# A change to a kernel

A Trainium2 kernel in raw Bass. Each change is traced through the code before it is run; then its result is given, and at the end why.

## The inputs

From the reference program:

~~~python
kernel_name = 'mk_seq_preln_d2_jaxref_r8_cc8c81'
~~~

The reference program's inputs, by name, type and shape:

~~~text
L0_attn_x: float32 [8, 512, 128]
L0_attn_qkv_w: float32 [128, 384]
L0_attn_qkv_b: float32 [384]
L0_attn_qn_scale: float32 [8]
L0_attn_qn_bias: float32 [8]
L0_attn_kn_scale: float32 [8]
L0_attn_kn_bias: float32 [8]
L0_attn_ttt_gate: float32 [128, 512]
L0_attn_ttt_val: float32 [128, 512]
L0_attn_ttt_proj: float32 [512, 128]
L0_attn_proj_w: float32 [128, 128]
L0_attn_proj_b: float32 [128]
L0_ffn_centroids: float32 [8, 128]
L0_ffn_ln_g: float32 [8, 128]
L0_ffn_ln_b: float32 [8, 128]
L0_ffn_w1: float32 [8, 512, 128]
L0_ffn_b1: float32 [8, 512]
L0_ffn_w2: float32 [8, 128, 512]
L0_ffn_b2: float32 [8, 128]
L1_attn_Wq: float32 [8, 8]
L1_attn_Wk: float32 [8, 8]
L1_attn_Wv: float32 [8, 8]
L1_ffn_integration_weight: float32 [128]
L1_ffn_mu: float32 [128]
L1_ffn_router_w1: float32 [128, 32]
L1_ffn_router_b1: float32 [32]
L1_ffn_router_w2: float32 [32, 8]
L1_ffn_router_b2: float32 [8]
L1_ffn_halt_w1: float32 [128, 32]
L1_ffn_halt_b1: float32 [32]
L1_ffn_halt_w2: float32 [32, 1]
L1_ffn_halt_b2: float32 [1]
L1_ffn_expert_w1: float32 [8, 256, 64]
L1_ffn_expert_b1: float32 [8, 64]
L1_ffn_expert_w2: float32 [8, 64, 384]
L1_ffn_expert_b2: float32 [8, 384]
L1_ffn_shared_w1: float32 [256, 64]
L1_ffn_shared_b1: float32 [64]
L1_ffn_shared_w2: float32 [64, 384]
L1_ffn_shared_b2: float32 [384]
L1_ffn_shared_weight: float32 []
L1_ffn_refine_w1: float32 [128, 256]
L1_ffn_refine_b1: float32 [256]
L1_ffn_refine_w2: float32 [256, 128]
L1_ffn_refine_b2: float32 [128]
~~~

## The kernel

This version passes the check below. Parts that the changes do not touch are left out, as marked.

~~~python
from contextlib import ExitStack
import concourse.bass as bass
import numpy as np
from concourse import mybir
FP32 = mybir.dt.float32
BF16 = mybir.dt.bfloat16
F32R = mybir.dt.float32r
I32 = mybir.dt.int32
U32 = mybir.dt.uint32
ALU = mybir.AluOpType
ACT = mybir.ActivationFunctionType
AXX = mybir.AxisListType.X
P = 128
SEQS, SEQ = 8, 512
TOKENS = SEQS * SEQ
TILES = TOKENS // P
# ... lines 17 to 42 left out
def constant_columns():
    row = np.arange(P)[:, None]
    col = np.arange(P)[None, :]
    sel = np.zeros((P, 2 * PAIRS, P))
# ... lines 47 to 71 left out
    for name, a in parts.items():
        a = np.asarray(a, np.float32)
        cols[name] = (at, at + a.shape[1])
        at += a.shape[1]
# ... lines 76 to 78 left out
    def __init__(self, eng, sem, base=0):
        self.eng, self.sem, self.base, self.n = eng, sem, base, 0
# ... lines 81 to 103 left out
class Core:
# ... lines 105 to 107 left out
    def sb(self, ctx, name, shape, dt=FP32):
        return ctx.enter_context(self.nc.sbuf_tensor(name, shape, dt))
    def sem(self, name):
        self.sems.append(self.nc.alloc_semaphore(name=name))
        return self.sems[-1]
# ... lines 113 to 120 left out
def spread(ap, n=P):
    return row(ap).to_broadcast([n, ap.shape[0]])
# ... lines 123 to 125 left out
def load_phase(k):
# ... lines 127 to 129 left out
    with nc.Block() as block:
# ... lines 131 to 137 left out
        def _(dve):
            dve.memset(k.act_scratch[:, :], 1.0)
            dve.memset(k.zeros[:, :], 0.0).then_inc(ready, 1)
# ... lines 141 to 148 left out
def statistics_phase(k, name, mean, rstd, st, src=None):
# ... lines 150 to 152 left out
    n = mean.shape[1]
# ... lines 154 to 409 left out
def gradient_phase(k, name):
    nc = k.nc
    m = {n: k.sem(f"{name}_{n}") for n in (
# ... lines 413 to 415 left out
        "dgate_added", "table_ready")}
    G_BANK, V_BANK, HT_BANK, R_BANK, DH_BANK, PROJ_BANK, VAL_BANK, GATE_BANK = k.bank
    LAST = TILES - 1
    with ExitStack() as ctx:
        def sb(n, shape, dt=FP32):
            return k.sb(ctx, f"{name}_{n}", shape, dt)
        def two(n, shape, dt=FP32):
            return [sb(f"{n}{a}", shape, dt) for a in range(2)]
# ... lines 424 to 443 left out
        with nc.Block() as block:
# ... lines 445 to 463 left out
            def _(pe):
# ... lines 465 to 512 left out
                for b in (PROJ_BANK, VAL_BANK, GATE_BANK):
                    nc.tensor.matmul(b[:, :], k.zeros[:, 0:P], k.zeros[:, :], start=True, stop=False)
# ... lines 515 to 523 left out
            def _(act):
# ... lines 525 to 545 left out
                nc.scalar.activation(k.act_scratch[:, 1:2], k.act_scratch[:, 0:1], ACT.Sqrt).then_inc(m["table_ready"], 1)
                act.wait_ge(m["table_ready"], 1)
# ... lines 548 to 610 left out
def muon_phase(k, name, next_table):
# ... lines 612 to 618 left out
    m = {n: k.sem(f"{name}_{n}") for n in (
# ... lines 620 to 622 left out
        "step_done", "updated", "I_ready", "table_ready")}
    with ExitStack() as ctx:
# ... lines 625 to 639 left out
        with nc.Block() as block:
# ... lines 641 to 718 left out
            def _(act):
# ... lines 720 to 745 left out
                nc.scalar.activation(k.act_scratch[:, 1:2], k.act_scratch[:, 0:1], next_table).then_inc(m["table_ready"], 1)
                act.wait_ge(m["table_ready"], 1)
# ... lines 748 to 813 left out
def query_phase(k, clear):
# ... lines 815 to 820 left out
    with ExitStack() as ctx:
# ... lines 822 to 831 left out
        with nc.Block() as block:
            @block.sync
            def _(sp):
                sp.dma_start(pw[:, :], d["L0_attn_proj_w"]).then_inc(loaded, 16)
                sp.dma_start(pb[:, :], spread(d["L0_attn_proj_b"])).then_inc(loaded, 16)
                for to in clear:
                    n = to.shape[1] // 2 if to.shape[1] > P else P
                    cells = to.rearrange("(p a) (b c) -> p (a b) c", p=P, c=n)
                    sp.dma_start(cells, k.zeros[:, 0:2 * n].bitcast(FP32).unsqueeze(1).to_broadcast([P, cells.shape[1], n])
# ... lines 841 to 1015 left out
                nc.tensor.matmul(k.bank[4][:, 0:TILES * E], k.c("before"), flat, start=True, stop=True)
# ... lines 1017 to 1060 left out
def sort_phase(k, f):
    nc, d = k.nc, k.dram
    w_loaded, bias_loaded, lnb_ready = k.sem("experts_loaded"), k.sem("b_loaded"), k.sem("lnb_spread")
    scattered, sorted_loaded = k.sem("xl_scattered"), k.sem("sorted_loaded")
# ... lines 1065 to 1068 left out
    with ExitStack() as ctx:
# ... lines 1070 to 1072 left out
        with nc.Block() as block:
            @block.sync
            def _(sp):
# ... lines 1076 to 1082 left out
                sp.wait_ge(scattered, 16 * TILES)
# ... lines 1084 to 1088 left out
            def _(pool):
                for t in range(TILES):
                    pool.indirect_dma_start(out=f.sorted_in, out_offset=bass.IndirectOffsetOnAxis(ap=f.pos[:, t:t + 1], axis=0),
                                            in_=f.xl[:, t, :], in_offset=None).then_inc(scattered, 16)
# ... lines 1093 to 1134 left out
def experts_phase(k, f):
# ... lines 1136 to 1143 left out
    with ExitStack() as ctx:
# ... lines 1145 to 1169 left out
        with nc.Block() as block:
# ... lines 1171 to 1179 left out
            def _(pool):
# ... lines 1181 to 1185 left out
                for t in range(TILES):
                    pool.indirect_dma_start(out=fetched[:, t, :], out_offset=None, in_=f.sorted_out,
                                            in_offset=bass.IndirectOffsetOnAxis(ap=f.pos[:, t:t + 1], axis=0)
# ... lines 1189 to 1421 left out
def route_phase(k, g):
# ... lines 1423 to 1425 left out
    hid_done, hid_ready, log_done, log_copied = k.sem("r_hid_done"), k.sem("r_hid_ready"), k.sem("log_done"), k.sem("log_copied")
# ... lines 1427 to 1437 left out
    with ExitStack() as ctx:
        be = k.sb(ctx, "expert_bias", [E, BIAS])
# ... lines 1440 to 1479 left out
        with nc.Block() as block:
# ... lines 1481 to 1537 left out
            def _(pool):
                @pairs(pool)
                def _(i, a):
# ... lines 1541 to 1544 left out
                    nc.gpsimd.tensor_tensor(tiles_of(g.stage, t)[:, :, 0:P], xc[:, :, :], per_token(k.rstd, t), ALU.mult
# ... lines 1546 to 1563 left out
                xs = g.stage[:, :, P + META:ROW]
                c.link(nc.gpsimd.tensor_tensor(xs, xs, g.rb2[:, :].unsqueeze(1).to_broadcast([P, TILES, P]), ALU.add))
            @block.tensor
            def _(pe):
                pe.wait_ge(loaded, 80)
                def logits(t):
                    pe.wait_ge(hid_ready, t + 1)
# ... lines 1571 to 1575 left out
                for t in range(CHUNKS):
# ... lines 1577 to 1579 left out
                    for j in range(CT):
                        last = nc.tensor.transpose(k.bank[0][:, j * P:(j + 1) * P], g.stage[:, t * CT + j, 0:P], k.ident)
# ... lines 1582 to 1585 left out
                    nc.tensor.matmul(k.bank[1][0:RH, :], w1[:, :], xT[a][:, :], start=True, stop=True
                                     ).then_inc(hid_done, 1)
# ... lines 1588 to 1590 left out
                nc.tensor.matmul(k.bank[4][:, 0:TILES * E], k.c("before"), flat, start=True, stop=True)
# ... lines 1592 to 1594 left out
            def _(act):
# ... lines 1596 to 1598 left out
                def _(i, a):
                    t = i * 2 + a
                    act.wait_ge(xT_done, t + 1)
                    wait(act, hid_done, t - 1)
                    nc.scalar.copy(xT[a][:, :], k.bank[0][:, :]).then_inc(xT_copied, 1)
                    act.wait_ge(hid_done, t + 1)
                    wait(act, log_done, t)
                    nc.scalar.activation(hid[:, :], k.bank[1][0:RH, :], ACT.Gelu, bias=b1[:, 0:1]).then_inc(hid_ready, 1)
# ... lines 1607 to 1610 left out
            def _(dve):
# ... lines 1612 to 1616 left out
                nc.vector.memset(g.stage[:, :, P:P + META], 0.0).then_inc(order, 1)
# ... lines 1618 to 1622 left out
                def _(i):
                    dve.wait_ge(xf_ready, i + 1)
                    xs = tiles_of(g.stage, i)
# ... lines 1626 to 1652 left out
                c.mark(nc.vector.tensor_tensor(ex[:, 0, :], rk[:, 0, :], rk[:, 1, :], ALU.max))
                c.mark(nc.vector.tensor_tensor(ex[:, 1, :], rk[:, 0, :], rk[:, 1, :], ALU.min))
                c.link(nc.vector.tensor_tensor(one[:, :], best[:, 0, :], best[:, 1, :], ALU.add))
                c.mark(nc.vector.tensor_scalar(ex[:, :, :], ex[:, :, :], -1.0, float(E), ALU.mult, ALU.add))
                c.link(nc.vector.reciprocal(one[:, :], one[:, :]))
                c.link(nc.vector.tensor_scalar(bit2[:, :, :], ex[:, :, :], 4.0, None, ALU.is_ge))
                c.link(nc.vector.scalar_tensor_tensor(out=ex[:, :, :], in0=bit2[:, :, :], scalar=-4.0, in1=ex[:, :, :],
                                                      op0=ALU.mult, op1=ALU.add))
                c.link(nc.vector.tensor_scalar(bit1[:, :, :], ex[:, :, :], 2.0, None, ALU.is_ge))
                c.mark(nc.vector.scalar_tensor_tensor(out=pair[:, :, :], in0=bit2[:, :, :], scalar=2.0, in1=bit1[:, :, :],
                                                      op0=ALU.mult, op1=ALU.add))
                c.link(nc.vector.scalar_tensor_tensor(out=low[:, :, :], in0=bit1[:, :, :], scalar=-2.0, in1=ex[:, :, :],
                                                      op0=ALU.mult, op1=ALU.add))
                c.mark(nc.vector.tensor_tensor(same[:, :], pair[:, 0, :], pair[:, 1, :], ALU.is_equal))
                c.mark(nc.vector.tensor_scalar(alt[:, :], pair[:, 0, :], -0.5, 2.5, ALU.mult, ALU.add))
                c.link(nc.vector.tensor_tensor(bit1[:, :, :], bit1[:, :, :], low[:, :, :], ALU.subtract))
                c.mark(mul(nc, alt[:, :], alt[:, :], pair[:, 0, :]))
                c.link(mul(nc, bit1[:, :, :], bit1[:, :, :], same[:, :].unsqueeze(1).to_broadcast([P, 2, TILES])))
                c.mark(nc.vector.scalar_tensor_tensor(out=cls[:, :], in0=pair[:, 1, :], scalar=-1.0, in1=alt[:, :],
                                                      op0=ALU.add, op1=ALU.add))
                c.link(nc.vector.tensor_tensor(low[:, :, :], low[:, :, :], bit1[:, :, :], ALU.add))
                c.link(nc.vector.scalar_tensor_tensor(out=alt[:, :], in0=bit2[:, 0, :], scalar=6.0, in1=cls[:, :],
                                                      op0=ALU.add, op1=ALU.subtract))
                c.link(mul(nc, alt[:, :], alt[:, :], same[:, :]))
                c.link(nc.vector.tensor_tensor(cls[:, :], cls[:, :], alt[:, :], ALU.add))
                c.link(nc.vector.tensor_scalar(cls[:, :], cls[:, :], -1.0, float(E), ALU.mult, ALU.add))
                nc.vector.tensor_tensor(oh[:, :, :], over_e(cls[:, :]), rank8, ALU.is_equal).then_inc(oh_ready, 1)
                c.mark(nc.vector.tensor_scalar(inv[:, :, :], low[:, :, :], -1.0, 1.0, ALU.mult, ALU.add))
                dve.wait_ge(sw_ready, 1)
                c.link(nc.vector.tensor_scalar(sw[:, 1:2], sw[:, 0:1], -1.0, 1.0, ALU.mult, ALU.add))
                c.link(nc.vector.tensor_scalar(one[:, :], one[:, :], sw[:, 1:2], None, ALU.mult))
                c.mark(nc.vector.tensor_scalar(g.weight[:, 2, :], k.c("ones")[:, 0:SORTED], sw[:, 0:1], None, ALU.mult))
                for s in range(2):
                    c.mark(mul(nc, wgt[:, s, :], sel[:, 0, :], best[:, s, :]))
                for s in range(2):
                    c.mark(mul(nc, bit2[:, s, :], sel[:, 1, :], best[:, 1 - s, :]))
                    at = P + 6 * s
                    c.mark(nc.vector.tensor_copy(g.stage[:, :, at:at + 3], inv[:, s, :].unsqueeze(2).to_broadcast([P, TILES, 3])))
                    c.mark(nc.vector.tensor_copy(g.stage[:, :, at + 3:at + 6], low[:, s, :].unsqueeze(2).to_broadcast([P, TILES, 3])))
                c.link(nc.vector.tensor_copy(g.stage[:, :, P + KINDS + 2], k.c("token")))
                c.link(nc.vector.tensor_tensor(wgt[:, :, :], wgt[:, :, :], bit2[:, :, :], ALU.add))
                for s in range(2):
                    c.mark(mul(nc, g.stage[:, :, P + KINDS + s], wgt[:, s, :], one[:, :]))
                dve.wait_ge(count_done, 1)
                tot_ps = k.bank[5][:, 0:TILES * E].rearrange("p (t e) -> p e t", e=E)
                pre_ps = k.bank[4][:, 0:TILES * E].rearrange("p (t e) -> p t e", e=E)
                c.link(nc.vector.tensor_copy(total[:, :, :], tot_ps))
                def flat(t):
                    return t[:, :, :].rearrange("p e t -> p (e t)")
                c.link(nc.vector.tensor_tensor_scan(flat(incl), k.c("starts"), flat(total), 0.0, ALU.mult, ALU.add))
                c.mark(nc.vector.tensor_tensor(total[:, :, :], incl[:, :, :], total[:, :, :], ALU.subtract))
                c.link(nc.vector.tensor_tensor(cmp[:, :, :], incl[:, :, TILES - 1:TILES].to_broadcast([P, E, TILES]),
                                               k.c("tilestart").unsqueeze(1).to_broadcast([P, E, TILES]), ALU.is_gt))
                c.link(nc.vector.tensor_reduce(ntile[:, :], cmp[:, :, :], AXX, ALU.add))
                c.link(nc.vector.tensor_tensor_scan(ends[:, :], k.c("ones")[:, 0:E], ntile[:, :], 0.0, ALU.mult, ALU.add))
                c.link(nc.vector.tensor_tensor(firsts[:, :], ends[:, :], ntile[:, :], ALU.subtract))
                c.link(nc.vector.tensor_scalar(firsts[:, :], firsts[:, :], float(P), None, ALU.mult))
                c.link(nc.vector.tensor_tensor(total[:, :, :], total[:, :, :],
                                               firsts[:, :].unsqueeze(2).to_broadcast([P, E, TILES]), ALU.add))
                c.link(nc.vector.tensor_tensor(key[:, :, :], pre_ps, total[:, :, :].rearrange("p e t -> p t e"), ALU.add))
                c.link(mul(nc, key[:, :, :], key[:, :, :], oh[:, :, :]))
                c.link(nc.vector.tensor_reduce(pos[:, :], key[:, :, :], AXX, ALU.add))
                c.link(nc.vector.tensor_copy(g.pos[:, :], pos[:, :]))
                slots = k.c("slot").unsqueeze(2).to_broadcast([P, SORTED, E - 1])
                c.link(nc.vector.tensor_tensor(scmp[:, :, 0:E - 1], slots,
                                               ends[:, 0:E - 1].unsqueeze(1).to_broadcast([P, SORTED, E - 1]), ALU.is_ge))
                c.link(nc.vector.tensor_reduce(scls[:, :], scmp[:, :, 0:E - 1], AXX, ALU.add))
                c.link(nc.vector.tensor_scalar(scls[:, :], scls[:, :], -1.0, float(E), ALU.mult, ALU.add))
                c.link(nc.vector.tensor_tensor(scmp[:, :, :], scls[:, :].unsqueeze(2).to_broadcast([P, SORTED, E]),
                                               k.c("rank8").unsqueeze(1).to_broadcast([P, SORTED, E]), ALU.is_equal))
                for s in range(2):
                    c.link(mul(nc, sgrp[:, :, :], scmp[:, :, :],
                               k.c(f"group{s}").unsqueeze(1).to_broadcast([P, SORTED, E])))
                    c.link(nc.vector.tensor_reduce(sg[:, :, s], sgrp[:, :, :], AXX, ALU.add))
                c.link(nc.vector.tensor_copy(g.group[:, :, :], sg[:, :, :]))
                dve.wait_ge(xr_ready, CHUNKS)
def dynamics_phase(k, g, out):
    nc = k.nc
    ROUNDS = SORTED // (2 * CT)
    STEPS = [(it, u) for it in range(2) for u in range(2)]
# ... lines 1733 to 1743 stand in the diff
    rows = out.rearrange("s t c -> (s t) c")
    z_use, h_use = {}, {}
    def use(table, *key):
        table[key] = len(table)
    def refined_in(i, n):
        return (i - 1, n) if n < 2 and i > 0 else None
    def behind(i, n):
        return (i, n - 1) if n else (i - 1, 3)
    def prepared_in(i, n):
        return (i + 1) * 2 + n - 2 if n >= 2 and i < LAST else None
    for c in range(2):
        use(z_use, "kind", c)
        use(z_use, "x", c)
    for i in range(ROUNDS):
        for n, (it, u) in enumerate(STEPS):
            use(h_use, i, n, 0)
            use(h_use, i, n, 1)
            if refined_in(i, n):
                use(h_use, "refine", i - 1, n, 0)
                use(h_use, "refine", i - 1, n, 1)
            use(h_use, i, n, 2)
            if refined_in(i, n):
                use(z_use, "refined", i - 1, n)
            if prepared_in(i, n) is not None:
                use(z_use, "kind", prepared_in(i, n))
                use(z_use, "x", prepared_in(i, n))
            if n in (1, 2):
                use(z_use, "vel", i, n - 1)
            if (i, n) != (0, 0):
                use(z_use, "state", *behind(i, n))
    for u in range(2):
        if u == 1:
            use(z_use, "state", LAST, 3)
        for j in range(2):
            use(h_use, "refine", LAST, u, j)
        use(z_use, "refined", LAST, u)
    def bank_of(h):
        return HB[h % 3]
    with ExitStack() as ctx:
        def two(n, shape, dt=FP32):
            return [k.sb(ctx, f"{n}{u}", shape, dt) for u in range(2)]
        kind = [two(f"kindT{r}", [META, SEQ], BF16) for r in range(2)]
        x0T, xr = g.spare[0:2], g.spare[2:4]
        xT, vT = two("stateT", [P, SEQ]), two("velT", [P, SEQ])
        state, vel = two("state", [P, SEQ]), two("vel", [P, SEQ])
        hp = two("expert_hidden", [P, 2, SEQ])
        hr = two("refine_hidden", [P, 2, SEQ])
        tt = two("tanh_a_g", [P, 2, 3, SEQ])
        bb = two("ctrl_b", [P, 3, SEQ])
        xm = two("x_minus_mu", [P, SEQ])
        th = two("halt", [P, CT])
        xx = two("result", [P, SEQ])
        L = k.sb(ctx, "softplus", [P, 3, SEQ])
        s1 = k.sb(ctx, "sum_v", [P, SEQ])
        s2 = k.sb(ctx, "sum_g", [P, SEQ])
        w1 = two("tile_w1", [P, CT, 2, 2 * P])
        idf = k.sb(ctx, "row_number_f", [P, SORTED])
        ids = k.sb(ctx, "row_number", [P, SORTED], I32)
        def tiles(t):
            return t.rearrange("p (t c) -> p t c", c=P)
        def chunk(c):
            return slice(c * CT, (c + 1) * CT)
        def state_in(i, u, it):
            return g.sorted[:, chunk(i * 2 + u), 0:P] if it == 0 else tiles(state[u][:, :])
        def first_column(it):
            return P if it == 0 else 0
        with nc.Block() as block:
            @block.sync
            def _(sp):
                def sorted_rows(c, cols):
                    return g.rows[c * SEQ:(c + 1) * SEQ, cols].rearrange("(t p) c -> p t c", p=P)
                def weights(c):
                    group = nc.values_load_multi_w_load_instructions(
                        g.group[0:1, c * CT:(c + 1) * CT, :].rearrange("p t s -> p (t s)"), [mybir.EngineType.SP],
                        min_val=0, max_val=E - 1,
                        skip_runtime_bounds_check_because="it picks one of eight constants between 0 and 7")[1]
                    for t in range(CT):
                        for s in range(2):
                            sp.dma_start(w1[c % 2][:, t, s, :], g.w1rows[:, bass.ds(group[t * 2 + s] * (2 * P), 2 * P)]
                                         ).then_inc(w1_loaded[c % 2], 16)
                def rows_to_add_to(i, u):
# ... lines 1825 to 1831 stand in the diff
                    rows_to_add_to(0, u)
                for i in range(1, ROUNDS):
                    for u in range(2):
                        sp.wait_ge(m["hid_done"], h_use[i - 1, 2 + u, 1] + 1)
                        weights(i * 2 + u)
                    for u in range(2):
                        sp.wait_ge(m["z_read"], z_use["refined", i - 1, u] + 1)
                        rows_to_add_to(i, u)
                for u in range(2):
                    sp.wait_ge(stored[u], 16 * CT * ROUNDS)
            @block.gpsimd
            def _(pool):
                def spread_row(t):
                    return t[:, :].unsqueeze(1).to_broadcast([P, CT, P])
                def output(i, u):
                    c = i * 2 + u
                    pool.wait_ge(m["z_read"], z_use["refined", i, u] + 1)
                    pool.wait_ge(m["meta_ready"], 2 * (c + 1))
                    for t in range(CT):
                        pool.indirect_dma_start(out=rows, out_offset=bass.IndirectOffsetOnAxis(
                            ap=ids[:, c * CT + t:c * CT + t + 1], axis=0), in_=xx[u][:, t * P:(t + 1) * P], in_offset=None,
# ... lines 1853 to 1859 stand in the diff
                        if it == 0:
                            pool.wait_ge(sorted_loaded[i * 2 + u], 16)
                        wait(pool, m["state_ready"], o - 1)
                        nc.gpsimd.tensor_tensor(tiles(xm[u][:, :]), state_in(i, u, it), spread_row(g.mu), ALU.subtract
                                                ).then_inc(m["xm_ready"], 1)
                        if refined_in(i, n):
                            output(i - 1, n)
                output(LAST, 0)
                output(LAST, 1)
            @block.tensor
            def _(pe):
                def transposed(z, src, rows=P):
                    wait(pe, m["z_read"], z)
                    for j in range(CT):
                        last = nc.tensor.transpose(Z[0:rows, j * P:(j + 1) * P], src(j), k.ident)
                    last.then_inc(m["z_done"], 1)
                def kind_of(c):
                    pe.wait_ge(sorted_loaded[c], 16)
                    transposed(z_use["kind", c], lambda j: g.sorted[:, c * CT + j, P:P + META], META)
                def x_of(c):
                    transposed(z_use["x", c], lambda j: g.sorted[:, c * CT + j, 0:P])
                def block_of(t):
                    return lambda j: t[:, j * P:(j + 1) * P]
                def state_of(i, n):
                    pe.wait_ge(m["state_ready"], i * 4 + n + 1)
                    transposed(z_use["state", i, n], block_of(state[n % 2]))
                def groups_of(c):
                    return nc.values_load_multi_w_load_instructions(
                        g.group[0:1, c * CT:(c + 1) * CT, :].rearrange("p t s -> p (t s)"), [mybir.EngineType.PE],
                        min_val=0, max_val=E - 1,
                        skip_runtime_bounds_check_because="it picks one of eight constants between 0 and 7")[1]
                def refine_hidden(i, u, j):
                    h = h_use["refine", i, u, j]
                    wait(pe, m["hid_ready"], h - 2)
                    nc.tensor.matmul(bank_of(h)[:, :], g.rw1[:, j * P:(j + 1) * P], xT[u][:, :], start=True, stop=True
                                     ).then_inc(m["hid_done"], 1)
                def refined(i, u):
                    pe.wait_ge(m["hid_ready"], h_use["refine", i, u, 1] + 1)
                    wait(pe, m["z_read"], z_use["refined", i, u])
                    for t in range(CT):
                        for j in range(2):
                            last = nc.tensor.matmul(Z[:, t * P:(t + 1) * P], hr[u][:, j, t * P:(t + 1) * P],
                                                    g.rw2[:, j, :], start=j == 0, stop=j == 1)
                    last.then_inc(m["z_done"], 1)
                def step(i, n):
                    (it, u), o = STEPS[n], i * 4 + n
                    c, c0 = i * 2 + u, first_column(it)
                    kT = kind[i % 2][u]
                    group = groups_of(c)
                    if it == 0:
                        pe.wait_ge(m["z_read"], z_use["x", c] + 1)
                        moving = [x0T[u]]
                        pe.wait_ge(w1_loaded[u], 16 * 2 * CT * (i + 1))
                    else:
                        pe.wait_ge(m["z_read"], z_use["state", i, u] + 1)
                        moving = [xT[u], vT[u]]
                    def expert_hidden(s):
                        h = h_use[i, n, s]
                        hb = bank_of(h)
                        wait(pe, m["hid_ready"], h - 2)
                        for t in range(CT):
                            cols = slice(t * P, (t + 1) * P)
                            nc.tensor.matmul(hb[:, cols], g.b1flat[s][:, bass.ds(group[t * 2 + s] * P, P)], kT[0:KINDS, cols],
                                             start=True, stop=False)
                            for kt, x in enumerate(moving):
                                last = nc.tensor.matmul(hb[:, cols], w1[u][:, t, s, kt * P:(kt + 1) * P], x[:, cols],
                                                        start=False, stop=kt == len(moving) - 1)
                        last.then_inc(m["hid_done"], 1)
                    expert_hidden(0)
                    expert_hidden(1)
                    if refined_in(i, n):
                        pe.wait_ge(m["z_read"], z_use["state", i - 1, 2 + n] + 1)
                        refine_hidden(i - 1, n, 0)
                        refine_hidden(i - 1, n, 1)
                    h = h_use[i, n, 2]
                    wait(pe, m["hid_ready"], h - 2)
                    for kt, x in enumerate(moving):
                        last = nc.tensor.matmul(bank_of(h)[:, :], g.w1s[:, kt, :], x[:, :], start=kt == 0,
                                                stop=kt == len(moving) - 1)
                    last.then_inc(m["hid_done"], 1)
                    for t in range(CT):
                        cols = slice(t * P, (t + 1) * P)
                        for s in range(3):
                            x = t * 3 + s
                            cb = CB[x % 4]
                            wait(pe, m["ctrl_read"], o * SETS + x - 3)
                            if t == 0:
                                pe.wait_ge(m["hid_ready"], h_use[i, n, s] + 1)
                            if (t, s) == (CT - 1, 2) and o:
                                state_of(*behind(i, n))
                            if s == 2:
                                last = nc.tensor.matmul(cb[:, c0:CTRL + 1], g.hs[u][:, cols], g.w2s[:, c0:], start=True, stop=True)
                            else:
                                at = bass.ds(group[t * 2 + s] * CTRL + c0, CTRL - c0)
                                nc.tensor.matmul(cb[:, c0:CTRL], kT[0:KINDS, cols], g.b2flat[s][:, at], start=True, stop=False)
                                last = nc.tensor.matmul(cb[:, c0:CTRL], hp[u][:, s, cols], g.w2flat[:, at], start=False, stop=True)
                            last.then_inc(m["ctrl_done"], 1)
                        if t == 0 and refined_in(i, n):
                            refined(i - 1, n)
                        if t == 0 and prepared_in(i, n) is not None:
                            kind_of(prepared_in(i, n))
                        if t == 1 and prepared_in(i, n) is not None:
                            x_of(prepared_in(i, n))
# ... lines 1963 to 1971 stand in the diff
                for u in range(2):
                    if u == 1:
                        state_of(LAST, 3)
                    pe.wait_ge(m["z_read"], z_use["state", LAST, 2 + u] + 1)
                    for j in range(2):
                        refine_hidden(LAST, u, j)
                    refined(LAST, u)
            @block.scalar
            def _(act):
                def read_z(z, to, rows=P):
                    act.wait_ge(m["z_done"], z + 1)
                    nc.scalar.copy(to, Z[0:rows, :]).then_inc(m["z_read"], 1)
                def kind_of(c):
                    read_z(z_use["kind", c], kind[c // 2 % 2][c % 2][:, :], META)
                def x_of(c):
                    read_z(z_use["x", c], x0T[c % 2][:, :])
                def refine_gelu(i, u, j):
                    h = h_use["refine", i, u, j]
                    act.wait_ge(m["hid_done"], h + 1)
                    nc.scalar.activation(hr[u][:, j, :], bank_of(h)[:, :], ACT.Gelu, bias=g.rb1[:, j:j + 1]
                                         ).then_inc(m["hid_ready"], 1)
                def softplus(o):
                    for part, cols in enumerate((slice(0, EARLY), slice(EARLY, SEQ))):
                        act.wait_ge(m["min_ready"], o * 2 + part + 1)
                        nc.scalar.activation(L[:, :, cols], L[:, :, cols], ACT.Exp).then_inc(m["exp_ready"], 1)
                    act.wait_ge(m["exp_ready"], o * 2 + 2)
                    nc.scalar.activation(L[:, :, :], L[:, :, :], ACT.Ln, bias=1.0).then_inc(m["ln_ready"], 1)
                def step(i, n):
                    (it, u), o = STEPS[n], i * 4 + n
                    def gelu(s, to, rows, bias):
                        h = h_use[i, n, s]
                        act.wait_ge(m["hid_done"], h + 1)
                        nc.scalar.activation(to, bank_of(h)[0:rows, :], ACT.Gelu, bias=bias).then_inc(m["hid_ready"], 1)
                    gelu(0, hp[u][:, 0, :], P, 0.0)
                    gelu(1, hp[u][:, 1, :], P, 0.0)
                    if refined_in(i, n):
                        refine_gelu(i - 1, n, 0)
                        refine_gelu(i - 1, n, 1)
                    gelu(2, g.hs[u][0:ONE, :], ONE, g.b1s[:, 0:1])
                    wait(act, m["table_ready"], o)
                    nc.scalar.activation(k.act_scratch[:, 1:2], k.act_scratch[:, 0:1], ACT.Exp).then_inc(m["table_ready"], 1)
                    for t in range(CT):
                        cols = slice(t * P, (t + 1) * P)
                        for s in range(3):
                            x = t * 3 + s
                            cb = CB[x % 4]
                            act.wait_ge(m["ctrl_done"], o * SETS + x + 1)
                            if x == 0:
                                wait(act, m["state_ready"], o - 1)
                            if s == 2:
                                nc.scalar.activation(th[u][:, t:t + 1], cb[:, CTRL:CTRL + 1], ACT.Tanh, scale=0.5)
                            if it == 0:
                                nc.scalar.activation(tt[u][:, 1, s, cols], cb[:, 2 * P:CTRL], ACT.Tanh, scale=0.5)
                            else:
                                nc.scalar.activation(tt[u][:, :, s, cols], cb[:, 0:CTRL].rearrange("p (n c) -> p n c", c=P)[:, 0:3:2, :],
                                                     ACT.Tanh, scale=0.5)
                            nc.scalar.copy(bb[u][:, s, cols], cb[:, P:2 * P]).then_inc(m["ctrl_read"], 1)
                            if (t, s) == (1, 0) and prepared_in(i, n) is not None:
                                kind_of(prepared_in(i, n))
                            if (t, s) == (2, 0) and prepared_in(i, n) is not None:
                                x_of(prepared_in(i, n))
                    softplus(o)
                for c in range(2):
                    kind_of(c)
                    x_of(c)
                for i in range(ROUNDS):
                    for n in range(4):
                        step(i, n)
                for u in range(2):
                    for j in range(2):
                        refine_gelu(LAST, u, j)
            @block.vector
            def _(dve):
                c = Chain(dve, m["order"])
                def meta(n):
                    at = chunk(n)
                    dve.wait_ge(sorted_loaded[n], 16)
                    c.mark(nc.vector.tensor_copy(g.weight[:, 0:2, at], g.sorted[:, at, P + KINDS:P + KINDS + 2].rearrange("p t s -> p s t")))
                    c.link(nc.vector.tensor_scalar(idf[:, at], g.sorted[:, at, P + KINDS + 2], float(OFFSET), None, ALU.add))
                    nc.vector.tensor_copy(ids[:, at], idf[:, at]).then_inc(m["meta_ready"], 2)
                def clamp(o, u, cols, sets):
                    dve.wait_ge(m["ctrl_read"], o * SETS + sets)
                    wait(dve, m["state_ready"], o)
                    nc.vector.tensor_scalar(L[:, :, cols], bb[u][:, :, cols], CLAMP, None, ALU.min).then_inc(m["min_ready"], 1)
                def read_z(z, to):
                    dve.wait_ge(m["z_done"], z + 1)
                    nc.vector.tensor_copy(to, Z[:, :]).then_inc(m["z_read"], 1)
                def state_of(i, n):
                    read_z(z_use["state", i, n], xT[n % 2][:, :])
                def refined(i, u):
                    wait(dve, stored[u], i * 16 * CT)
                    dve.wait_ge(xr_loaded[u], 16 * (i + 1))
                    dve.wait_ge(m["z_done"], z_use["refined", i, u] + 1)
                    nc.vector.tensor_tensor(xx[u][:, :], xr[u][:, :], Z[:, :], ALU.add).then_inc(m["z_read"], 1)
# ... lines 2066 to 2130 left out
def emit(nc, dram, cols, out):
    with ExitStack() as ctx:
        k = Core(nc, ctx, dram)
        k.x = k.sb(ctx, "x_res", [P, TILES, P])
        k.const = k.sb(ctx, "const_sb", list(dram["const"].shape))
        k.zeros = k.sb(ctx, "zeros", [P, 512], BF16)
# ... lines 2137 to 2194 left out
        with ExitStack() as dyn:
            room = k.sb(dyn, "token_rows", [P, TILES * ROW])
            g.stage = room[:, :].rearrange("p (t c) -> p t c", c=ROW)
# ... lines 2198 to 2220 left out
def kernel(**inputs):
# ... lines 2222 to 2227 left out
    dram = {n: nc.dram_tensor(n, a.shape if a.ndim else (1,), mybir.dt.from_np(a.dtype), kind="ExternalInput").ap()
            for n, a in arrays.items()}
    arrays = {n: a.reshape(a.shape or (1,)) for n, a in arrays.items()}
# ... lines 2231 to 2234 left out
~~~

## The check

Each version is built for the chip and then run in the instruction-level simulator with its race detector on. The run must end, and the outputs must be finite and agree with the reference within bounds. A version can fail by a data race, a semaphore race, a deadlock, NaN or inf, wrong values, a read of memory that it has not written, or a refusal by the build. The simulator fills memory that was never written with NaN and refuses most reads of bytes that still belong to an earlier tile.

## Change 1, to the kernel above

~~~diff
--- before.py
+++ after.py
@@ -1733,11 +1733,15 @@
     SETS = 3 * CT
     LAST = ROUNDS - 1
     EARLY = (CT - 1) * P
+    nothing = k.zeros[:, :].bitcast(FP32)
+    ZCOLS = nothing.shape[1]
+    QUARTERS = 4
     Z, HB, CB = k.bank[0], k.bank[1:4], k.bank[4:8]
     m = {n: k.sem(n) for n in (
-        "scattered", "z_done", "z_read", "hid_done", "hid_ready", "ctrl_done", "ctrl_read", "min_ready", "table_ready",
+        "z_done", "z_read", "hid_done", "hid_ready", "ctrl_done", "ctrl_read", "min_ready", "table_ready",
         "exp_ready", "ln_ready", "xm_ready", "vel_ready", "state_ready", "meta_ready", "order")}
     sorted_loaded = [k.sem(f"sorted_loaded{c}") for c in range(2 * ROUNDS)]
+    scattered = [k.sem(f"scattered{q}") for q in range(QUARTERS)]
     xr_loaded = [k.sem(f"xr_loaded{u}") for u in range(2)]
     w1_loaded = [k.sem(f"w1_loaded{u}") for u in range(2)]
     stored = [k.sem(f"out_stored{u}") for u in range(2)]
@@ -1825,7 +1829,8 @@
                     sp.dma_start(tiles(xr[u][:, :]), sorted_rows(i * 2 + u, slice(P + META, ROW))).then_inc(xr_loaded[u], 16)
                 for u in range(2):
                     weights(u)
-                sp.wait_ge(m["scattered"], 16 * TILES)
+                for q in range(QUARTERS):
+                    sp.wait_ge(scattered[q], 16 * TILES // QUARTERS)
                 for c in range(2 * ROUNDS):
                     sp.dma_start(g.sorted[:, chunk(c), :], sorted_rows(c, slice(0, P + META))).then_inc(sorted_loaded[c], 16)
                 for u in range(2):
@@ -1853,7 +1858,7 @@
                             bounds_check=TOKENS - 1, oob_is_err=False).then_inc(stored[u], 16)
                 for t in range(TILES):
                     pool.indirect_dma_start(out=g.rows, out_offset=bass.IndirectOffsetOnAxis(ap=g.pos[:, t:t + 1], axis=0),
-                                            in_=g.stage[:, t, :], in_offset=None).then_inc(m["scattered"], 16)
+                                            in_=g.stage[:, t, :], in_offset=None).then_inc(scattered[t * QUARTERS // TILES], 16)
                 for i in range(ROUNDS):
                     for n, (it, u) in enumerate(STEPS):
                         o = i * 4 + n
@@ -1963,9 +1968,17 @@
                         if t == 2 and n in (1, 2):
                             pe.wait_ge(m["vel_ready"], i * 2 + n)
                             transposed(z_use["vel", i, n - 1], block_of(vel[n - 1]))
+                def zeros(n):
+                    for _ in range(n):
+                        nc.tensor.matmul(HB[0][:, 0:ZCOLS], nothing[:, 0:P], nothing[:, :], start=True, stop=True)
+                for q in range(QUARTERS):
+                    pe.wait_ge(scattered[q], 16 * TILES // QUARTERS)
+                    zeros(28 if q < QUARTERS - 1 else 14)
                 for c in range(2):
                     kind_of(c)
+                    zeros(2)
                     x_of(c)
+                    zeros(2)
                 for i in range(ROUNDS):
                     for n in range(4):
                         step(i, n)
~~~

### Trace

1. The diff, hunk by hunk.
 - Constants: `nothing = k.zeros[:, :].bitcast(FP32)`, `ZCOLS`, `QUARTERS = 4`. They touch the SBUF tensor `zeros`.
 - Semaphores: the key `"scattered"` leaves `m`, and a list `scattered` of four semaphores arrives. Net three more.
 - SP: one wait for `16 * TILES` becomes four waits for `16 * TILES // QUARTERS`.
 - Pool: scatter t increments `scattered[t * QUARTERS // TILES]`.
 - PE: a function `zeros(n)` issues matmuls into `HB[0][:, 0:ZCOLS]`. PE gains four waits on `scattered`, bursts of 28, 28, 28 and 14 matmuls, then 2 after each `kind_of` and `x_of` of the prologue.

2. Shape of the new operand. `k.zeros = k.sb(ctx, "zeros", [P, 512], BF16)` holds 1024 bytes per partition. As FP32 that is 256 columns, so `ZCOLS` = 256. `query_phase` already slices the same tensor and bitcasts it to FP32, then calls `unsqueeze` on the result, so the bitcast yields an access pattern. `nothing[:, 0:P]` is [128, 128] and `nothing[:, :]` is [128, 256]. Both start at column 0 of the allocation.

3. Is the matmul legal? The stationary operand has 128 columns and K = 128. The moving operand has 256 columns, under 512. The output is 256 fp32, 1024 bytes of one 2 KiB bank, on 128 partitions. The Trainium skill's PSUM page allows one matmul output up to one bank and fp32 output. Both operands carry the same dtype, FP32, and no separate weight-load instruction is written. The bank tensor accepts a 512-column output elsewhere (`bank_of(h)[:, :]`), so 0:256 is in range. Legal.

4. Who wrote `zeros`? `dve.memset(k.zeros[:, :], 0.0).then_inc(ready, 1)` in `load_phase` covers all 512 bf16 columns, so all 1024 bytes that the FP32 view reads. bf16 zero bits read as fp32 give zero. The tensor is allocated on the outer `ctx` of `emit`, not on `dyn`, so it lives through this phase. The printed uses in between (`gradient_phase` matmuls, `query_phase` DMAs) only read. Could the memset be unordered with PE here? It sits in an earlier block. In this phase PE also waits first on scatters whose indices `g.pos` derive from many later steps. The product is 0 everywhere, and neither NaN nor stale bytes enter.

5. Quarter arithmetic. TILES = 4096 / 128 = 32. t = 0 gives 0, t = 7 gives 28 // 32 = 0, t = 8 gives 32 // 32 = 1, t = 15 gives 60 // 32 = 1, t = 16 gives 2, t = 24 gives 3, t = 31 gives 124 // 32 = 3. Eight scatters each add 16, so each semaphore ends at 128. The wait is `16 * 32 // 4` = 128. It equals the full total.

6. Can a wait at 128 be met by the wrong increments? Eight DMAs in flight share one semaphore, and the DMA page warns that intermediate counts can mix completions. Here every wait is for the final sum, so every one of the eight must have posted all 16. No DMA of another quarter feeds the same semaphore. SP then passes only after four totals, meaning all 32 scatters have landed, exactly the guarantee of the old 512. The reads of `g.rows` through `sorted_rows` and `rows_to_add_to` stay behind that point on SP. Two engines waiting on one semaphore without a clear between them introduces no second meaning.

7. Does a user of `m["scattered"]` remain? SP's wait and Pool's increment were the printed ones, and both are rewritten. The rest of the vector block lies in lines left out and shows nothing either way. The printed code of SP, Pool, PE and ACT, and the printed part of DVE, hold no other use.

8. Names and the number of semaphores. `scattered0` to `scattered3` collide with no printed name: `sort_phase` uses `xl_scattered`. The list is created through `k.sem`, so it is appended to `self.sems` like the rest. The core has 256 semaphores, of which some are reserved. The total in use, and how `Core` returns them, is in lines left out, so three more cannot be summed up. Inside the phase `scattered` the Python list is captured by the SP, Pool and PE functions; none assigns it. `zeros` takes `n`, and its `_` is local. `step` has its own `n`, untouched.

9. Does the new PE wait close a cycle? PE now stalls at its head until all scatters land. Pool's first instructions are those 32 scatters, with no wait before them. They need `g.pos` and `g.stage`, complete from the previous phase. SP needs only the group loads and the w1 DMAs before its own waits; the prints show no wait on PE before `sorted_loaded`. ACT's first act waits `z_done`, DVE's `meta` waits `sorted_loaded`. None of these stands in front of Pool. PE was also bound to `sorted_loaded[0]`, which itself follows all scatters, so the wait is implied by an old one. No cycle.

10. Bank occupancy on entry. `HB[0]` is `k.bank[1]`. The last printed reader in `route_phase` is ACT's `nc.scalar.activation(hid[:, :], k.bank[1][0:RH, :], ACT.Gelu, ...)`. Could the first zero matmul hit that read? The first zero matmul follows `pe.wait_ge(scattered[0], 128)`. Those scatters read `g.pos`, written by DVE after `dve.wait_ge(count_done, 1)`, and PE in that phase waited `hid_ready, t + 1` for the logits before counting. So the Gelu reads lie behind the chain, apart from the hand-over of `g.pos` between the two blocks, which the scatter itself needs.

11. Bank use inside the phase. During the prologue ACT runs `nc.scalar.copy(to, Z[0:rows, :])` on bank 0, while PE writes zeros to bank 1. Distinct banks cannot collide under the PSUM rule. For c = 0: `kind_of(0)` writes Z, 2 zeros go to bank 1, `x_of(0)` waits `z_read` 1 and writes Z, 2 zeros; c = 1 likewise. The printed readers of bank 1, 2 and 3 are ACT's Gelus, and each waits for `hid_done`. `zeros` carries no `then_inc`, so `hid_done` stays 0 until `expert_hidden(0)` has finished. No reader sees the bank early.

12. From zeros to the first real use. `h_use[0, 0, 0]` = 0, so `bank_of(0)` is `HB[0]`. The first matmul there has `start=True` for columns 0:128 and follows on the same queue; the TensorE page states that matmuls start and complete in program order, and only weight loads are pulled ahead. The weight load of a zero matmul reads constant `zeros` bytes, so pulling it ahead is harmless. Then each of the four column groups opens with `start=True`, clearing the bank's bits and overwriting, and closes before the next opens. Columns 256:512, untouched by zeros, are overwritten too. No zero matmul is issued between a start and its accumulating partner: the prologue ends before `step(0, 0)`, and `step` has none.

13. Do the repeated zero writes race with each other? 98 + 8 = 106 matmuls write the same 1 KiB in order on one engine and one tile position. The collision warning concerns different engines or different row tiles; K = 128 uses the full array each time. Ordered.

14. Counts kept by others. `z_done` and `z_read` indices come from `z_use`, which the change leaves alone, and zeros increments neither. `hid_done` thresholds in SP (`h_use[i - 1, 2 + u, 1] + 1`) are unchanged as well.

15. Weighing. No fault was met in the printed code. The riskiest new access is the zero matmul into `HB[0]`, shared with the hidden-layer groups; it is closed by in-order completion on TensorE and by the first `start=True` in `expert_hidden`. What remains open is the semaphore total and a hidden use of the old key. The bursts look like clock warming with a full result kept, so the forecast is that the version passes.

Verdict before the run: it passes the check (chance of passing: 90 in 100).

### Result

The version passed the check. It also gave the right result on a Trainium2 chip.

## Why change 1 passed

A near version failed with a semaphore race:

~~~text
SemaphoreRace: PE (I-7571) waits for semaphore $125 scattered >= 144, which can be met by Pool (I-7286) (incremented it to 16), Pool (I-7289) (incremented it to 32), Pool (I-7292) (incremented it to 48), Pool (I-7295) (incremented it to 64), Pool (I-7298) (incremented it to 80), Pool (I-7301) (incremented it to 96), Pool (I-7304) (incremented it to 112), Pool (I-7307) (incremented it to 128), Pool (I-7310) (incremented it to 144) and also by Pool (I-7331) (incremented it to 256), Pool (I-7334) (incremented it to 272), Pool (I-7337) (incremented it to 288), Pool (I-7340) (incremented it to 304), Pool (I-7343) (incremented it to 320), Pool (I-7346) (incremented it to 336), Pool (I-7349) (incre [cut]
~~~

From that version to this one:

~~~diff
--- before.py
+++ after.py
@@ -1736,9 +1736,11 @@
     nothing = k.zeros[:, :].bitcast(FP32)
     ZCOLS = nothing.shape[1]
+    QUARTERS = 4
     Z, HB, CB = k.bank[0], k.bank[1:4], k.bank[4:8]
     m = {n: k.sem(n) for n in (
-        "scattered", "z_done", "z_read", "hid_done", "hid_ready", "ctrl_done", "ctrl_read", "min_ready", "table_ready",
+        "z_done", "z_read", "hid_done", "hid_ready", "ctrl_done", "ctrl_read", "min_ready", "table_ready",
         "exp_ready", "ln_ready", "xm_ready", "vel_ready", "state_ready", "meta_ready", "order")}
     sorted_loaded = [k.sem(f"sorted_loaded{c}") for c in range(2 * ROUNDS)]
+    scattered = [k.sem(f"scattered{q}") for q in range(QUARTERS)]
     xr_loaded = [k.sem(f"xr_loaded{u}") for u in range(2)]
     w1_loaded = [k.sem(f"w1_loaded{u}") for u in range(2)]
@@ -1828,5 +1830,6 @@
                 for u in range(2):
                     weights(u)
-                sp.wait_ge(m["scattered"], 16 * TILES)
+                for q in range(QUARTERS):
+                    sp.wait_ge(scattered[q], 16 * TILES // QUARTERS)
                 for c in range(2 * ROUNDS):
                     sp.dma_start(g.sorted[:, chunk(c), :], sorted_rows(c, slice(0, P + META))).then_inc(sorted_loaded[c], 16)
@@ -1856,5 +1859,5 @@
                 for t in range(TILES):
                     pool.indirect_dma_start(out=g.rows, out_offset=bass.IndirectOffsetOnAxis(ap=g.pos[:, t:t + 1], axis=0),
-                                            in_=g.stage[:, t, :], in_offset=None).then_inc(m["scattered"], 16)
+                                            in_=g.stage[:, t, :], in_offset=None).then_inc(scattered[t * QUARTERS // TILES], 16)
                 for i in range(ROUNDS):
                     for n, (it, u) in enumerate(STEPS):
@@ -1969,8 +1972,7 @@
                     for _ in range(n):
                         nc.tensor.matmul(HB[0][:, 0:ZCOLS], nothing[:, 0:P], nothing[:, :], start=True, stop=True)
-                for t in range(TILES // 4, TILES):
-                    pe.wait_ge(m["scattered"], 16 * (t + 1))
-                    zeros(3)
-                zeros(12)
+                for q in range(QUARTERS):
+                    pe.wait_ge(scattered[q], 16 * TILES // QUARTERS)
+                    zeros(28 if q < QUARTERS - 1 else 14)
                 for c in range(2):
                     kind_of(c)
~~~

The place most easily broken is PE pacing its zero matmuls on scatters still in flight. The near version gave all 32 scatters one semaphore and let PE wait for partial sums, `pe.wait_ge(m["scattered"], 16 * (t + 1))` from t = 8. The message names the first of these, `>= 144`: nine increments up to 144 can meet it, and so can later ones, listed from 256. Those later increments are ordered neither after the wait nor after the nine that it counted, so the sum does not say which scatters landed.

This version uses `then_inc(scattered[t * QUARTERS // TILES], 16)`. Each semaphore receives eight scatters, 8 * 16 = 128, and both SP and PE wait for `16 * TILES // QUARTERS` = 128. No other increment exists on it, so only all eight together meet the wait. SP's four waits still cover all 32 scatters, as 512 did before.

The deciding rule, that an increment which a wait does not count must be ordered after the wait or after the increments that it counts, lies behind the message. The Trainium skill's DMA page supports it: DMAs in flight that share a semaphore can fill each other's count, and only the full increment shows that the data landed.

The zero matmuls write `HB[0]`, whose first real group opens with `start=True` on the same in-order engine.

The trace in hindsight. Steps 5 and 6 decided the case: t = 0 to 7, 8 to 15, 16 to 23 and 24 to 31 fall to semaphores 0 to 3, eight each, and every wait equals the total of 128. Step 13's count also holds: 28 * 3 + 14 + 8 = 106.

Steps 7 and 8 left open a hidden use of the old key and the semaphore total; the pass settles both for this build. Steps 4, 9 and 10 lean partly on left-out lines: block hand-over, and where the last `logits` call and `count_done` stand. The simulator pass shows no race there, and the chip run gave the right result.

To carry over. When an engine is made to wait on progress of several DMAs in flight, check that every increment which a wait does not count is ordered after the wait or after the increments that it counts; where one is ordered after neither, a semaphore of its own for each group, waited on for its full total, removes the race.
